# A change to a kernel

A Trainium2 kernel in raw Bass. Each change is traced through the code before it is run; then its result is given, and at the end why.

## The inputs

From the reference program:

~~~python
kernel_name = 'mk_audio_tower_d2_tok_audfeat256_r4_128345'
~~~

The reference program's inputs, by name, type and shape:

~~~text
x: float32 [8, 750, 64]
L0_tok_w_real: float32 [64, 64, 16]
L0_tok_w_imag: float32 [64, 64, 16]
L0_tok_phases: float32 [16]
L0_attn_Wk: float32 [64, 64]
L0_attn_bk: float32 [64]
L0_attn_Wq: float32 [64, 64]
L0_attn_bq: float32 [64]
L0_attn_Wv: float32 [64, 64]
L0_attn_bv: float32 [64]
L0_attn_Wr: float32 [64, 64]
L0_attn_br: float32 [64]
L0_ffn_w1s: float32 [255, 64]
L0_ffn_b1s: float32 [255]
L0_ffn_w2s: float32 [255, 64, 64]
L0_ffn_b2s: float32 [255, 64]
L1_attn_A_log: float32 [64, 16]
L1_attn_W_B: float32 [16, 64]
L1_attn_W_C: float32 [16, 64]
L1_attn_W_delta: float32 [64, 64]
L1_attn_b_delta: float32 [64]
L1_attn_D_param: float32 [64]
L1_ffn_router_w: float32 [8, 64]
L1_ffn_w1: float32 [8, 64, 64]
L1_ffn_b1: float32 [8, 64]
L1_ffn_w2: float32 [8, 64, 64]
L1_ffn_b2: float32 [8, 64]
~~~

## The kernel

This version passes the check below. Parts that the changes do not touch are left out, as marked.

~~~python
from contextlib import ExitStack
import numpy as np
import concourse.bass as bass
from concourse import mybir
F32 = mybir.dt.float32
BF16 = mybir.dt.bfloat16
I32 = mybir.dt.int32
ALU = mybir.AluOpType
ACT = mybir.ActivationFunctionType
AX = mybir.AxisListType.X
B, SIN, D = 8, 750, 64
TAPS = 16
S = SIN - TAPS + 1
J = 7
P = S // J
JA = 4
NA, NB = JA * P, (J - JA) * P
EPS = 1e-5
HEADS, DK = 8, 8
DEPTH = 8
NODES = 2 ** DEPTH - 1
INNER = 2 ** (DEPTH - 1) - 1
PRE = 32
SLOTS = 12
CH = SLOTS // 2
TILE = 128
NT = 78
ROW = 80
STATE = 16
EXPERTS = 8
BT = B * J
SW = S + 1
HALF = SW // 2
LANES = 16
assert (B * S + PRE * (TILE - 1)) // TILE <= NT
def after(step, times, names):
    return times * len(names) + names.index(step) + 1
def rounds(eng, body):
    for u in range(2):
        body(u, u, False)
    with eng.Fori(1, B // 2) as turn:
        for u in range(2):
            body(turn * 2 + u, u, True)
# ... lines 44 to 57 left out
def tiles(eng, seg, first, second=None):
    lo, hi = seg * SEGT, (seg + 1) * SEGT
    if second is None:
        first(lo, 0, seg > 0)
        first(lo + 1, 1, seg > 0)
        with eng.Fori(lo // 2 + 1, hi // 2) as turn:
            first(turn * 2, 0, True)
            first(turn * 2 + 1, 1, True)
        return
    first(lo, 0, seg > 0)
    first(lo + 1, 1, seg > 0)
    second(lo, 0, seg > 0)
    with eng.Fori(lo // 2 + 1, hi // 2) as turn:
        first(turn * 2, 0, True)
        second(turn * 2 - 1, 1, True)
        first(turn * 2 + 1, 1, True)
        second(turn * 2, 0, True)
    second(hi - 1, 1, True)
LN_VEC = ["sum", "mean", "centred", "square_sum", "normal"]
LN_ACT = ["square", "log", "rstd"]
# ... lines 78 to 81 left out
A3V = ["qt0", "qt1", "ctxm", "ksum", "krec", "mixn", "resid"]
A3A = ["et"]
T1P = ["xt", "st", "c0", "c1", "c2", "c3"]
SCP = ["xt", "z", "b0", "c0", "b1", "c1"]
SCA = ["xt0", "xt1", "z", "abs", "exp", "log", "b0", "c0", "b1", "c1"]
SCV = ["relu", "delta", "xd"]
FIV = ["skip", "h0", "h1"]
MOP = ["xt", "route", "ct"] + [f"{n}{g}" for g in range(4) for n in ("up", "rep")] + ["down"]
MOA = ["xt0", "xt1", "exp", "ct0", "ct1"] + [f"gelu{g}" for g in range(4)]
MOV = (["max", "sub", "sum", "rec", "prob", "top1", "eq1", "cand1", "first1", "hot1", "rest", "top2", "eq2", "cand2", "first2",
        "hot2", "both", "topsum", "guard", "guardrec", "kept", "comb"] + [f"gated{g}" for g in range(4)] + ["out"])
PREP_AT = {3: ["xt"], 6: ["z"], 15: ["b0", "c0", "b1", "c1"]}
CHUNKS = [(0, 2), (2, 4), (4, 6), (6, 7)]
T1A = ["xt0", "xt1", "s0", "s1", "s2", "s3"]
T1V = ["bit0", "bit1"] + [f"{n}{q}" for q in range(4) for n in ("pick", "hot")] + [f"lev{l}" for l in range(DEPTH)]
RK_ROWS = 37
RK_GROUPS = RK_ROWS + 4
SEG = 3
SEGT = NT // SEG
def program(nc, x, conv_r, conv_i, phase, att_k, att_qv, att_r, att_i, head_mask, ident, tree_1, tree_2, tree_b2,
            path, tri, tile_base, ssm_a, ssm_b, ssm_c, ssm_dt, ssm_bd, ssm_d, sel_d, sel_y,
            moe_r, moe_1, moe_2, moe_b2, sel_e, out):
    with ExitStack() as ctx:
        def sb(name, shape, dt=F32):
            return ctx.enter_context(nc.sbuf_tensor(name, shape, dt))
        def region(name, words):
            whole = sb(name, [128, words])
            def phase_buffers():
                at = [0]
                def take(shape, dt=F32):
                    n = int(np.prod(shape[1:]))
                    w = n if dt != BF16 else n // 2
                    ap = whole[0:shape[0], at[0]:at[0] + w]
                    at[0] += w
                    assert at[0] <= words, (name, at[0])
                    if dt != F32:
                        ap = ap.bitcast(dt)
                    if len(shape) == 3:
                        ap = ap.rearrange("p (a b) -> p a b", a=shape[1])
                    if len(shape) == 4:
                        ap = ap.rearrange("p (a b c) -> p a b c", a=shape[1], b=shape[2])
                    return ap
                return take
            return phase_buffers
        def sem(name):
            return ctx.enter_context(nc.semaphore(name))
        xi_dram = nc.dram_tensor("xi_dram", [B, S * D], F32, kind="Internal")
        sorted_dram = nc.dram_tensor("sorted_dram", [TILE * NT, ROW], F32, kind="Internal")
        y_dram = nc.dram_tensor("y_dram", [TILE * NT, D], F32, kind="Internal")
        ps = ctx.enter_context(nc.psum_tensor("ps", [128, 8, 512], F32))
# ... lines 132 to 140 left out
        front = region("front", 13900)
        take = front()
# ... lines 143 to 147 left out
        qsm = take([P, 2, BT]); qn = take([P, 2, J * D]); et = take([P, 2, J * D]); qt = take([D, 2, S])
        ctm = take([D, 2, D]); kr = take([D, 2, 2]); mixn = take([D, 2, D])
        take = front()
        rt = take([128, NT, ROW]); ys = take([128, NT, D])
        take = front()
        yg = take([P, BT, D])
        xe = take([65, 2, SW]); ct = take([EXPERTS, 2, SW]); gl = take([128, 2, SW])
        gs = take([128, 4, SW])
        mid = region("mid", 10600)
        take = mid()
        xt = take([65, 2, S]); bits = take([128, 2, S + 1], BF16)
        scr = take([P, 2, 2 * NODES]); pick = take([P, 2, J * NODES])
        take = mid()
        tot = take([P, PRE, BT + 1]); inc = take([P, PRE, BT + 1]); rank = take([P, BT, PRE]); gel = take([P, 2, BT, DEPTH])
        side = take([P, 6, BT]); cnt = take([P, 2, PRE]); cnti = take([P, PRE], I32); slf = take([P, 3, BT])
        cmp = take([1, NT, PRE]); pff = take([1, 2, NT])
        take = mid()
        zt = take([128, 2, 7 * 128]); zz = take([128, 2, 7 * 128])
        take = mid()
        asc = take([128, 8]); wb = take([128, 128]); wc = take([128, 128]); wdt = take([128, 128]); bdc = take([128, 1])
        dsc = take([128, 1]); seld = take([128, 8 * 128]); sely = take([128, 248])
        za = take([128, SW]); zb = take([128, SW]); zl = take([128, SW]); zr = take([128, SW]); yt = take([128, SW]); xp = take([P, J, 2, D])
        mor = take([D, EXPERTS]); mo1 = take([65, EXPERTS * D]); mo2 = take([128, 4 * D]); mob = take([EXPERTS, D])
        sele = take([EXPERTS, EXPERTS * D]); rankw = take([P, EXPERTS])
        small = [take([P, 2, J * EXPERTS]) for _ in range(12)]
        tiny = [take([P, 2, J]) for _ in range(10)]
        oo = take([P, 2, J * D])
        rear = region("rear", PRE * CH * D + PRE * D)
        take = rear()
        w2t = take([128, PRE * CH * D]); b2t = take([SLOTS, PRE * D])
        take = rear()
        xs = take([128, 2, SW]); dl = take([128, 2, SW]); xd = take([128, 2, SW]); brep = take([128, 2, SW]); crep = take([128, 2, SW])
        da = take([128, 2, SW]); xdb = take([128, 2, SW]); hs = take([128, 2, SW]); hc = take([128, 2, SW])
        block = ctx.enter_context(nc.Block())
        s_w = sem("weights_in"); s_cw = sem("conv_weights_in"); s_x = [sem("xw_in0"), sem("xw_in1")]
        s_ph = sem("phase_vec"); s_pha = sem("phase_act"); s_const = sem("constants_set")
        conv_done = sem("conv_done"); h_set = sem("h_set")
        ln_vec = [sem(f"ln{n}_vec") for n in range(4)]; ln_act = [sem(f"ln{n}_act") for n in range(4)]
        xi_out = [sem("xi_out0"), sem("xi_out1")]; xi_in = [sem("xi_in0"), sem("xi_in1")]
        a2p = sem("proj_pe"); a2v = sem("proj_vec"); a2a = sem("proj_act")
        a3p = sem("mix_pe"); a3v = sem("mix_vec"); a3a = sem("mix_act")
        s_sw = sem("scan_weights_in"); sset = sem("scan_const_set"); scp = sem("scan_prep_pe"); sca = sem("scan_prep_act"); scv = sem("scan_prep_vec")
        d_pe = sem("delta_spread"); x_pe = sem("xdelta_spread"); da_act = sem("decay"); xdb_vec = sem("drive"); scan_vec = sem("scanned")
        hc_pool = sem("read_out"); y_sum = sem("y_sum"); fiv = sem("scan_out_vec"); back_pe = sem("back_pe")
        mop = sem("expert_pe"); moa = sem("expert_act"); mov = sem("expert_vec"); hx_pool = sem("residual_pool"); row_out = [sem("row_out0"), sem("row_out1")]
        s_tw = sem("tree_weights_in"); row_set = sem("row_set"); tset = sem("tree_const_set")
        t1p = sem("score_pe"); t1a = sem("score_act"); t1v = sem("score_vec")
        rkv = sem("rank_vec"); rkp = sem("rank_pe"); rka = sem("rank_act")
# ... lines 196 to 199 left out
        def slot(b, u):
            return 8 * b + 16 - 8 * u
        def halves(ap):
            return ap.rearrange("p (n w) -> p n w", n=2)
        def v3(ap, j=J):
            return ap.rearrange("p (j d) -> p j d", j=j)
        @block.sync
        def _(sp):
# ... lines 208 to 210 left out
            def load_window(b, u, again):
                if again:
                    sp.wait_ge(conv_done, b - 1)
                sp.dma_start(xw[0:64, u, :], x[:, b, :]).then_inc(s_x[u], 16)
                sp.dma_start(xw[64:128, u, 0:SIN - 1], x[:, b, 1:SIN]).then_inc(s_x[u], 16)
            def store_xi(b, u, again):
                sp.wait_ge(ln_vec[0], after("normal", b, LN_VEC))
                sp.dma_start(xi_dram[b].rearrange("(p j d) -> p j d", p=P, j=J), xn[:, u, :, 0:D]).then_inc(xi_out[u], 16)
# ... lines 219 to 232 left out
            def load_xi(b, u, again):
                sp.wait_ge(xi_out[u], slot(b, u))
                if again:
                    sp.wait_ge(a3p, after("out", b - 2, A3P))
                sp.dma_start(xi[0:D, u, :], xi_dram[b].rearrange("(c s) -> c s", c=D)).then_inc(xi_in[u], 16)
            rounds(sp, load_xi)
            for n in range(SEG):
                sp.wait_ge(scattered, 16 * BT)
                sp.dma_start(rt[:, n * SEGT:(n + 1) * SEGT, :],
                             sorted_dram.ap().rearrange("(p g) w -> p g w", p=128)[:, n * SEGT:(n + 1) * SEGT, :]
                             ).then_inc(sorted_in[n], 16)
            for n in range(SEG):
                sp.wait_ge(y_act, (n + 1) * SEGT)
                sp.dma_start(y_dram.ap().rearrange("(p g) w -> p g w", p=128)[:, n * SEGT:(n + 1) * SEGT, :],
                             ys[:, n * SEGT:(n + 1) * SEGT, :]).then_inc(y_out, 16)
            sp.wait_ge(y_pe, NT)
            sp.wait_ge(z_act, NT)
            for dst, src in ((asc, ssm_a), (wb, ssm_b), (wc, ssm_c), (wdt, ssm_dt), (bdc, ssm_bd), (dsc, ssm_d), (seld, sel_d),
                             (sely, sel_y), (mor, moe_r), (mo1, moe_1), (mo2, moe_2), (mob, moe_b2), (sele, sel_e)):
                sp.dma_start(dst, src).then_inc(s_sw, 16)
            def store(b, u, again):
                sp.wait_ge(mov, after("out", b, MOV))
                sp.dma_start(out[b].rearrange("(p j) d -> p (j d)", j=J), oo[:, u, :]).then_inc(row_out[u], 16)
            rounds(sp, store)
            sp.wait_ge(row_out[0], slot(B - 2, 0))
            sp.wait_ge(row_out[1], slot(B - 1, 1))
        @block.gpsimd
        def _(pool):
            for dst, src in ((w1t, tree_1), (pth[:, 0:NODES], path), (trs, tri), (w2t, tree_2), (b2t, tree_b2), (base, tile_base)):
                pool.dma_start(dst[:, :], src).then_inc(s_tw, 16)
            pool.wait_ge(tset, 2)
            pool.dma_start(sorted_dram.ap().rearrange("(p g) w -> p g w", p=128),
                           zero[:, :].unsqueeze(1).broadcast_to([128, NT, ROW])).then_inc(zero_out, 16)
            def keep_rows(b, u, again):
                pool.wait_ge(ln_vec[1], after("normal", b, LN_VEC))
                pool.tensor_copy(rows[:, bass.ds(b * J, J), 0:D + 1], xn[:, u, :, :]).then_inc(row_set, 1)
            rounds(pool, keep_rows)
            pool.wait_ge(zero_out, 16)
            pool.wait_ge(row_set, B)
            pool.wait_ge(rkv, RK_ROWS)
            for i in range(BT):
                pool.indirect_dma_start(out=sorted_dram[:, :], out_offset=bass.IndirectOffsetOnAxis(ap=sli[:, 3, i:i + 1], axis=0),
                                        in_=rows[:, i, :], in_offset=None).then_inc(scattered, 16)
            def spread(g, u, again):
                if again:
                    pool.wait_ge(z_pe, g - 1)
                pool.tensor_tensor(zt[:, u, 512:768].rearrange("p (s d) -> p s d", s=4),
                                   rt[:, g, 76:80].unsqueeze(2).broadcast_to([128, 4, D]),
                                   rt[:, g, 0:D].unsqueeze(1).broadcast_to([128, 4, D]), ALU.mult).then_inc(z_pool, 1)
            for n in range(SEG):
                pool.wait_ge(sorted_in[n], 16)
                tiles(pool, n, spread)
            pool.wait_ge(y_out, 16 * SEG)
            for b in range(B):
                for i in range(b * J, (b + 1) * J):
                    pool.indirect_dma_start(out=yg[:, i, :], out_offset=None, in_=y_dram[:, :],
                                            in_offset=bass.IndirectOffsetOnAxis(ap=sli[:, 3, i:i + 1], axis=0)).then_inc(gathered[b], 16)
            for n in range(B // 2 * LANES):
                pool.wait_ge(scan_vec, n + 1)
                if n == 0:
                    pool.wait_ge(sca, after("c1", 0, SCA))
                elif n % LANES == 0:
                    pool.wait_ge(sca, after("c1", n // LANES, SCA))
                if n >= 2:
                    pool.wait_ge(y_sum, n - 1)
                pool.tensor_tensor(hc[:, n % 2, :], hs[:, n % 2, :], crep[:, n % LANES // 8, :], ALU.mult).then_inc(hc_pool, 1)
            def residual(b, u, again):
                pool.wait_ge(ln_vec[3], after("normal", b, LN_VEC))
                if again:
                    pool.wait_ge(row_out[u], slot(b - 2, u))
                pool.tensor_tensor(v3(oo[:, u, :]), v3(h[:, b, :]), xn[:, u, :, 0:D], ALU.add).then_inc(hx_pool, 1)
            rounds(pool, residual)
        @block.tensor
        def _(pe):
            pe.wait_ge(s_ph, 12)
            def conv(b, u, again):
                pe.wait_ge(s_x[u], 2 * slot(b, u))
                if again:
                    pe.wait_ge(h_set, b - 1)
                for j in range(J):
                    for k in range(TAPS // 2):
                        last = pe.matmul(ps[0:P, u, j * D:(j + 1) * D],
                                         xw[:, u, 2 * k + j:2 * k + j + J * (P - 1) + 1:J],
                                         weff[:, k * D:(k + 1) * D], start=(k == 0), stop=(k == TAPS // 2 - 1))
                last.then_inc(conv_done, 1)
# ... lines 318 to 410 left out
            def turn_round(g, u, again):
                pe.wait_ge(z_vec, g + 1)
                pe.wait_ge(z_pool, g + 1)
                if again:
                    pe.wait_ge(z_act, g - 1)
                pe.sem_inc(pe_gate)
                for c in range(7):
                    last = pe.transpose(ps[:, 2 * u + c // 4, (c % 4) * 128:(c % 4 + 1) * 128],
                                        zt[:, u, c * 128:(c + 1) * 128], idm[:, :])
                last.then_inc(z_pe, 1)
            def apply(g, u, again):
                pe.wait_ge(z_act, g + 1)
                if again:
                    pe.wait_ge(y_act, g - 1)
                pe.sem_inc(pe_gate)
                group = pe.value_load(pfi[0:1, bass.ds(g, 1)], min_val=0, max_val=PRE - 1)
                w2v = w2t[:, :].rearrange("p (g c d) -> p g c d", g=PRE, c=CH)
                for c in range(CH):
                    pe.matmul(ps[:, 4 + u, 0:D], zz[:, u, c * 128:(c + 1) * 128], w2v[:, group, c, :],
                              start=(c == 0), stop=False)
                pe.matmul(ps[:, 4 + u, 0:D], zz[0:SLOTS, u, 768:896], b2t[:, :].rearrange("p (g d) -> p g d", g=PRE)[:, group, :],
                          start=False, stop=True).then_inc(y_pe, 1)
            pe.wait_ge(rkv, RK_GROUPS)
            for n in range(SEG):
                pe.wait_ge(sorted_in[n], 16)
                tiles(pe, n, turn_round, apply)
            def prepare(q, part):
                u = q % 2
                if part == "xt":
                    pe.wait_ge(ln_vec[2], after("normal", 2 * q + 1, LN_VEC))
                    if q == 0:
                        pe.wait_ge(y_act, NT)
                        pe.wait_ge(s_sw, 16 * 13)
                    if q >= 2:
                        pe.wait_ge(fiv, after("h1", q - 2, FIV))
                    for j in range(J):
                        last = pe.transpose(ps[:, 6 + j // JA, (j % JA) * P:(j % JA + 1) * P], xp[:, j, :, :].rearrange("p b d -> p (b d)"), idm[0:P, 0:P])
                    last.then_inc(scp, 1)
                if part == "z":
                    pe.wait_ge(sca, after("xt1", q, SCA))
                    pe.wait_ge(sset, 1)
                    for n in range(2):
                        last = pe.matmul(ps[:, 6 + n, 0:HALF], wdt, xs[:, u, n * HALF:(n + 1) * HALF], start=True, stop=True)
                    last.then_inc(scp, 1)
                if part in ("b0", "c0", "b1", "c1"):
                    if part == "b0":
                        pe.wait_ge(sca, after("z", q, SCA))
                    else:
                        pe.wait_ge(sca, after({"c0": "b0", "b1": "c0", "c1": "b1"}[part], q, SCA))
                    r = 64 * int(part[1])
                    w = wb if part[0] == "b" else wc
                    for n in range(2):
                        last = pe.matmul(ps[:, 6 + n, 0:HALF], w[r:r + 64, :], xs[r:r + 64, u, n * HALF:(n + 1) * HALF],
                                         start=True, stop=True)
                    last.then_inc(scp, 1)
            for part in SCP:
                prepare(0, part)
            def sum_states(n):
                pe.wait_ge(hc_pool, n + 1)
                if n % LANES == 0 and n:
                    pe.wait_ge(fiv, after("skip", n // LANES - 1, FIV))
                for m in range(2):
                    last = pe.matmul(ps[:, 4 + m, 0:HALF], sely[:, 120 - 8 * (n % LANES):248 - 8 * (n % LANES)],
                                     hc[:, n % 2, m * HALF:(m + 1) * HALF], start=(n % LANES == 0), stop=(n % LANES == LANES - 1))
                last.then_inc(y_sum, 1)
            def back(q):
                pe.wait_ge(fiv, after("skip", q, FIV))
                if q < B // 2 - 1:
                    pe.wait_ge(sca, after("c1", q + 1, SCA))
                for j in range(J):
                    last = pe.transpose(ps[0:P, 6 + j // 4, (j % 4) * 128:(j % 4 + 1) * 128], yt[:, j:S:J], idm[:, :])
                last.then_inc(back_pe, 1)
            for q in range(B // 2):
                u = q % 2
                for k in range(LANES):
                    n = q * LANES + k
                    r, g = 64 * (k // 8), k % 8
                    if k == 0:
                        pe.wait_ge(scv, after("xd", q, SCV))
                    if n:
                        pe.wait_ge(da_act, n)
                    for m in range(2):
                        last = pe.matmul(ps[:, m, 0:HALF], seld[r:r + 64, g * 128:(g + 1) * 128], dl[r:r + 64, u, m * HALF:(m + 1) * HALF],
                                         start=True, stop=True)
                    last.then_inc(d_pe, 1)
                    if n:
                        pe.wait_ge(xdb_vec, n)
                    for m in range(2):
                        last = pe.matmul(ps[:, 2 + m, 0:HALF], seld[r:r + 64, g * 128:(g + 1) * 128], xd[r:r + 64, u, m * HALF:(m + 1) * HALF],
                                         start=True, stop=True)
                    last.then_inc(x_pe, 1)
                    if k:
                        sum_states(n - 1)
                    if q < B // 2 - 1 and k in PREP_AT:
                        for part in PREP_AT[k]:
# ... lines 506 to 557 left out
        def ln_act_steps(act, n, b, u):
            act.wait_ge(ln_vec[n], after("centred", b, LN_VEC))
            act.activation(sq[:, u, :], xc[:, u, :], ACT.Square).then_inc(ln_act[n], 1)
            act.wait_ge(ln_vec[n], after("square_sum", b, LN_VEC))
            act.activation(lv[:, u, :], vs[:, u, :], ACT.Ln, bias=eps[0:P, :], scale=1.0 / D).then_inc(ln_act[n], 1)
            act.wait_ge(ln_act[n], after("log", b, LN_ACT))
            act.activation(rs[:, u, :], lv[:, u, :], ACT.Exp, scale=-0.5).then_inc(ln_act[n], 1)
# ... lines 565 to 578 left out
        def _(act):
# ... lines 580 to 583 left out
            def conv_out(b, u, again):
                act.wait_ge(conv_done, b + 1)
                act.activation(h[:, b, :], ps[0:P, u, 0:448], ACT.Copy).then_inc(h_set, 1)
                ln_act_steps(act, 0, b, u)
            rounds(act, conv_out)
            def project(b, u, again):
                act.wait_ge(a2p, after("qv", b, A2P))
                if again:
                    act.wait_ge(a3p, after("ctx", b - 2, A3P))
                act.activation(qv[:, u, 0:512], ps[0:P, 2, :], ACT.Copy).then_inc(a2a, 1)
                act.activation(qv[:, u, 512:896], ps[0:P, 3, 0:384], ACT.Copy).then_inc(a2a, 1)
                act.wait_ge(a2v, after("nkmax", b, A2V))
                if again:
# ... lines 597 to 603 left out
            def mix(b, u, again):
                act.wait_ge(a3p, after("et", b, A3P))
                act.activation(et[:, u, :], ps[0:P, 4, 0:448], ACT.Copy).then_inc(a3a, 1)
            skewed(act, project, mix)
            def norm_tree(b, u, again):
                ln_act_steps(act, 1, b, u)
            def scores(b, u, again):
                act.wait_ge(t1p, after("xt", b, T1P))
                act.activation(xt[:, u, 0:NA], ps[0:D + 1, 0, 0:NA], ACT.Copy).then_inc(t1a, 1)
                act.activation(xt[:, u, NA:S], ps[0:D + 1, 1, 0:NB], ACT.Copy).then_inc(t1a, 1)
                for q, (lo, hi) in enumerate(CHUNKS):
                    act.wait_ge(t1p, after(f"c{q}", b, T1P))
                    if q >= 2:
                        act.wait_ge(t1v, after(f"pick{q - 2}", b, T1V))
                    elif not (not again and b == 0):
                        act.wait_ge(t1v, after(f"pick{q + 2}" if q == 0 else "pick3", b - 1, T1V))
                    n = (hi - lo) * NODES
                    act.activation(scr[:, q % 2, 0:n], ps[0:P, 4 + q % 2, 0:n], ACT.Copy).then_inc(t1a, 1)
            skewed(act, norm_tree, scores)
            act.wait_ge(t1v, after("lev7", B - 1, T1V))
# ... lines 624 to 626 left out
            def turned(g, u, again):
                act.wait_ge(z_pe, g + 1)
                if again:
                    act.wait_ge(y_pe, g - 1)
                act.activation(zz[:, u, :], ps[:, 2 * u:2 * u + 2, :].rearrange("p a c -> p (a c)")[:, 0:896], ACT.Copy).then_inc(z_act, 1)
            def result(g, u, again):
                act.wait_ge(y_pe, g + 1)
                act.activation(ys[:, g, :], ps[:, 4 + u, 0:D], ACT.Copy).then_inc(y_act, 1)
            for n in range(SEG):
                tiles(act, n, turned, result)
            def prepare(q, part):
                u = q % 2
                if part == "xt":
                    if q == 0:
                        act.wait_ge(s_sw, 16 * 13)
                        act.wait_ge(sset, 1)
                        act.activation(asc, asc, ACT.Exp).then_inc(sset, 1)
                    for b in (2 * q, 2 * q + 1):
                        ln_act_steps(act, 2, b, b % 2)
                    act.wait_ge(scp, after("xt", q, SCP))
                    dst = xs[:, u, 0:S].rearrange("c (p j) -> c j p", j=J)
                    act.activation(dst[:, 0:JA, :], ps[:, 6, 0:NA].rearrange("c (j p) -> c j p", p=P), ACT.Copy).then_inc(sca, 1)
                    act.activation(dst[:, JA:J, :], ps[:, 7, 0:NB].rearrange("c (j p) -> c j p", p=P), ACT.Copy).then_inc(sca, 1)
                if part == "z":
                    act.wait_ge(scp, after("z", q, SCP))
                    if q:
                        act.wait_ge(scv, after("relu", q - 1, SCV))
                    act.activation(halves(zb), ps[:, 6:8, 0:HALF], ACT.Identity, bias=bdc).then_inc(sca, 1)
                    act.wait_ge(sca, after("z", q, SCA))
                    act.activation(za, zb, ACT.Abs).then_inc(sca, 1)
                    act.wait_ge(sca, after("abs", q, SCA))
                    act.activation(za, za, ACT.Exp, scale=-1.0).then_inc(sca, 1)
                    act.wait_ge(sca, after("exp", q, SCA))
                    if q:
                        act.wait_ge(scv, after("delta", q - 1, SCV))
                    act.activation(zl, za, ACT.Ln, bias=1.0).then_inc(sca, 1)
                if part in ("b0", "c0", "b1", "c1"):
                    if part == "b0" and q:
                        act.wait_ge(xdb_vec, LANES * q)
                        act.wait_ge(hc_pool, LANES * q)
                    act.wait_ge(scp, after(part, q, SCP))
                    dst = (brep if part[0] == "b" else crep)[:, int(part[1]), :]
                    act.activation(halves(dst), ps[:, 6:8, 0:HALF], ACT.Copy).then_inc(sca, 1)
            for part in SCP:
                prepare(0, part)
            for q in range(B // 2):
                for k in range(LANES):
                    n = q * LANES + k
                    act.wait_ge(d_pe, n + 1)
                    if n >= 2:
                        act.wait_ge(scan_vec, n - 1)
                    if n == 0:
                        act.wait_ge(sset, 3)
                    act.activation(halves(da[:, n % 2, :]), ps[:, 0:2, 0:HALF], ACT.Exp, scale=asc[:, k % 8:k % 8 + 1]).then_inc(da_act, 1)
                    if q < B // 2 - 1 and k in PREP_AT:
                        for part in PREP_AT[k]:
                            prepare(q + 1, part)
            def first(b, u, again):
                act.wait_ge(mop, after("xt", b, MOP))
                act.activation(xe[:, u, 0:NA], ps[0:D + 1, 0, 0:NA], ACT.Copy).then_inc(moa, 1)
                act.activation(xe[:, u, NA:S], ps[0:D + 1, 1, 0:NB], ACT.Copy).then_inc(moa, 1)
                act.wait_ge(mov, after("sub", b, MOV))
                act.activation(small[1][:, u, :], small[0][:, u, :], ACT.Exp).then_inc(moa, 1)
                act.wait_ge(mop, after("ct", b, MOP))
                act.activation(ct[:, u, 0:NA], ps[0:EXPERTS, 0, 0:NA], ACT.Copy).then_inc(moa, 1)
                act.activation(ct[:, u, NA:S], ps[0:EXPERTS, 1, 0:NB], ACT.Copy).then_inc(moa, 1)
                for g in range(4):
                    act.wait_ge(mop, after(f"up{g}", b, MOP))
                    if g >= 2:
                        act.wait_ge(mov, after(f"gated{g - 2}", b, MOV))
                    act.activation(halves(gl[:, g % 2, :]), ps[:, 4:6, 0:HALF], ACT.Gelu).then_inc(moa, 1)
            def norm_moe(b, u, again):
                ln_act_steps(act, 3, b, u)
            skewed(act, norm_moe, first)
        @block.vector
        def _(dve):
# ... lines 703 to 716 left out
            dve.wait_ge(s_ph, 3)
            dve.scalar_tensor_tensor(ph[:, 2, :], ph[:, 1, :], -hi, ph[:, 0, :], ALU.mult, ALU.add).then_inc(s_ph, 1)
            dve.wait_ge(s_ph, 4)
            dve.scalar_tensor_tensor(ph[:, 2, :], ph[:, 1, :], -float(two_pi - hi), ph[:, 2, :], ALU.mult, ALU.add).then_inc(s_ph, 1)
# ... lines 721 to 729 left out
            def per_tap(row):
                return ph[:, row, :].unsqueeze(2).broadcast_to([128, 8, D])
# ... lines 732 to 736 left out
            def norm_conv(b, u, again):
                dve.wait_ge(h_set, b + 1)
                if again:
                    dve.wait_ge(xi_out[u], slot(b - 2, u))
                ln_vec_steps(dve, 0, b, u, xn[:, u, :, 0:D])
# ... lines 742 to 752 left out
                def heads(ap):
                    return ap.rearrange("p (j g k) -> p j g k", j=J, g=HEADS)
                def per_head(ap):
                    return ap.rearrange("p (j g) -> p j g", j=J)
# ... lines 757 to 785 left out
            def norm_tree(b, u, again):
                if again:
                    dve.wait_ge(t1p, after("xt", b - 2, T1P))
                    dve.wait_ge(row_set, b - 1)
                ln_vec_steps(dve, 1, b, u, xn[:, u, :, 0:D])
# ... lines 791 to 808 left out
            def step(ins):
                n_rk[0] += 1
                ins.then_inc(rkv, 1)
                dve.wait_ge(rkv, n_rk[0])
# ... lines 813 to 854 left out
            def spread(g, u, again):
                if again:
                    dve.wait_ge(z_pe, g - 1)
                dve.tensor_tensor(zt[:, u, 0:512].rearrange("p (s d) -> p s d", s=8),
                                  rt[:, g, 68:76].unsqueeze(2).broadcast_to([128, 8, D]),
                                  rt[:, g, 0:D].unsqueeze(1).broadcast_to([128, 8, D]), ALU.mult)
                dve.tensor_copy(zt[:, u, 768:768 + SLOTS], rt[:, g, 68:80]).then_inc(z_vec, 1)
            for n in range(SEG):
                dve.wait_ge(sorted_in[n], 16)
                tiles(dve, n, spread)
            def prepare(q, part):
                u = q % 2
                if part == "xt":
                    if q == 0:
                        dve.wait_ge(s_sw, 16 * 13)
                        dve.wait_ge(y_pe, NT)
                        dve.memset(xs[:, :, S:SW], 0.0).then_inc(sset, 1)
                        dve.wait_ge(sset, 2)
                        dve.tensor_scalar(asc, asc, -1.0, None, ALU.mult).then_inc(sset, 1)
                    for b in (2 * q, 2 * q + 1):
                        dve.wait_ge(gathered[b], 16 * J)
                        dve.tensor_tensor(h[:, b, :], yg[:, b * J:(b + 1) * J, :].rearrange("p j d -> p (j d)"), h[:, b, :],
                                          ALU.add).then_inc(h_tree, 1)
                    for b in (2 * q, 2 * q + 1):
                        dve.wait_ge(h_tree, b + 1)
                        if q:
                            dve.wait_ge(scp, after("xt", q - 1, SCP))
                        ln_vec_steps(dve, 2, b, b % 2, xp[:, :, b % 2, :])
                if part == "z":
                    dve.wait_ge(sca, after("z", q, SCA))
                    dve.tensor_scalar(zr, zb, 0.0, None, ALU.max).then_inc(scv, 1)
                    dve.wait_ge(scv, after("relu", q, SCV))
                    dve.wait_ge(sca, after("log", q, SCA))
                    if q >= 2:
                        dve.wait_ge(x_pe, LANES * (q - 1))
                    dve.tensor_tensor(dl[:, u, :], zr, zl, ALU.add).then_inc(scv, 1)
                    dve.wait_ge(scv, after("delta", q, SCV))
                    dve.tensor_tensor(xd[:, u, :], xs[:, u, :], dl[:, u, :], ALU.mult).then_inc(scv, 1)
            for part in SCP:
                prepare(0, part)
            for q in range(B // 2):
                for k in range(LANES):
                    n = q * LANES + k
                    dve.wait_ge(x_pe, n + 1)
                    if k % 8 == 0:
                        dve.wait_ge(sca, after(f"b{k // 8}", q, SCA))
                    if n >= 2:
                        dve.wait_ge(scan_vec, n - 1)
                    dve.tensor_tensor(halves(xdb[:, n % 2, :]), ps[:, 2:4, 0:HALF], halves(brep[:, k // 8, :]), ALU.mult).then_inc(xdb_vec, 1)
                    dve.wait_ge(xdb_vec, n + 1)
                    dve.wait_ge(da_act, n + 1)
                    if n >= 2:
                        dve.wait_ge(hc_pool, n - 1)
                    dve.tensor_tensor_scan(hs[:, n % 2, :], da[:, n % 2, :], xdb[:, n % 2, :], 0.0, ALU.mult, ALU.add).then_inc(scan_vec, 1)
                    if q < B // 2 - 1 and k in PREP_AT:
                        for part in PREP_AT[k]:
                            prepare(q + 1, part)
                dve.wait_ge(y_sum, LANES * (q + 1))
                if q:
                    dve.wait_ge(back_pe, q)
                dve.scalar_tensor_tensor(halves(yt), halves(xs[:, q % 2, :]), dsc, ps[:, 4:6, 0:HALF], ALU.mult, ALU.add).then_inc(fiv, 1)
                dve.wait_ge(back_pe, q + 1)
                for n, (lo, hi) in enumerate(((0, 4), (4, 7))):
                    hv = h[:, 2 * q:2 * q + 2, :].rearrange("p b (j d) -> p j b d", j=J)[:, lo:hi]
                    dve.tensor_tensor(hv, ps[0:P, 6 + n, 0:(hi - lo) * 128].rearrange("p (j b d) -> p j b d", b=2, d=D), hv,
                                      ALU.add).then_inc(fiv, 1)
            dve.wait_ge(fiv, after("h1", B // 2 - 1, FIV))
            for e in range(EXPERTS):
                dve.memset(rankw[:, e:e + 1], float(EXPERTS - e))
            dve.memset(xe[:, :, S:SW], 0.0)
            dve.memset(ct[:, :, S:SW], 0.0).then_inc(sset, 1)
            dve.wait_ge(sset, 4)
            def norm_moe(b, u, again):
                if again:
                    dve.wait_ge(mop, after("xt", b - 2, MOP))
                    dve.wait_ge(hx_pool, b - 1)
                elif b == 0:
                    dve.wait_ge(scp, after("xt", B // 2 - 1, SCP))
                ln_vec_steps(dve, 3, b, u, xn[:, u, :, 0:D])
            def first(b, u, again):
                e3 = [t[:, u, :].rearrange("p (j e) -> p j e", e=EXPERTS) for t in small]
                t2 = [t[:, u, :] for t in tiny]
                def wide(ap):
                    return ap.unsqueeze(2).broadcast_to([P, J, EXPERTS])
                rw = rankw[:, :].unsqueeze(1).broadcast_to([P, J, EXPERTS])
                lg = ps[0:P, 2, 0:J * EXPERTS].rearrange("p (j e) -> p j e", e=EXPERTS)
                def next_(name, ins):
                    ins.then_inc(mov, 1)
                    dve.wait_ge(mov, after(name, b, MOV))
# ... lines 944 to 955 left out
                next_("rest", dve.scalar_tensor_tensor(e3[6], e3[5], -2.0, e3[2], ALU.mult, ALU.add))
# ... lines 957 to 967 left out
                for g in range(4):
                    dve.wait_ge(moa, after(f"gelu{g}", b, MOA))
                    dve.wait_ge(mop, after(f"rep{g}", b, MOP))
                    dve.tensor_tensor(halves(gs[:, g, :]), halves(gl[:, g % 2, :]), ps[:, 6:8, 0:HALF], ALU.mult).then_inc(mov, 1)
                dve.wait_ge(mop, after("down", b, MOP))
                dve.wait_ge(hx_pool, b + 1)
                dve.tensor_tensor(oo[:, u, :], ps[0:P, 3, 0:448], oo[:, u, :], ALU.add).then_inc(mov, 1)
            skewed(dve, norm_moe, first)
def constants():
# ... lines 977 to 988 left out
    c["path"] = path
    tri = np.zeros((P, 2, P), np.float32)
    tri[:, 0, :] = np.triu(np.ones((P, P)), 1)
    tri[:, 1, :] = 1.0
    c["tri"] = tri.reshape(P, 2 * P)
    c["tile_base"] = (np.arange(NT, dtype=np.float32) * TILE).reshape(1, NT)
    sel_d = np.zeros((128, 8, 8, STATE), np.float32)
    for r in range(128):
        sel_d[r, (r % 64) // 8, r % 8, :] = 1.0
    c["sel_d"] = sel_d.reshape(128, 8 * 128)
    sel_y = np.zeros((128, 248), np.float32)
    for r in range(128):
        sel_y[r, 120 + r // STATE] = 1.0
    c["sel_y"] = sel_y
    c["sel_e"] = np.kron(np.eye(EXPERTS), np.ones((1, D))).astype(np.float32)
    return c
def layout(inputs):
# ... lines 1006 to 1008 left out
    for name, key in (("conv_r", "L0_tok_w_real"), ("conv_i", "L0_tok_w_imag")):
# ... lines 1010 to 1019 left out
        node[q] = ([2 ** s - 1 + (q >> (5 - s)) for s in range(6)] + [63 + 2 * q + s for s in range(2)]
                   + [127 + 4 * q + s for s in range(4)])
    w2 = g["L0_ffn_w2s"][node].reshape(PRE, CH, 2, D, D)
    a["tree_2"] = w2.transpose(2, 3, 0, 1, 4).reshape(128, PRE * CH * D)
    a["tree_b2"] = g["L0_ffn_b2s"][node].transpose(1, 0, 2).reshape(SLOTS, PRE * D)
    a["ssm_a"] = g["L1_attn_A_log"].reshape(8, 8 * STATE).T
    a["ssm_b"] = np.tile(g["L1_attn_W_B"].T, (2, 8))
    a["ssm_c"] = np.tile(g["L1_attn_W_C"].T, (2, 8))
    zero = np.zeros((D, D), np.float32)
    a["ssm_dt"] = np.block([[g["L1_attn_W_delta"].T, zero], [zero, g["L1_attn_W_delta"].T]])
    a["ssm_bd"] = np.tile(g["L1_attn_b_delta"], 2)[:, None]
    a["ssm_d"] = np.tile(g["L1_attn_D_param"], 2)[:, None]
    a["moe_r"] = g["L1_ffn_router_w"].T
    w1 = g["L1_ffn_w1"].transpose(1, 0, 2).reshape(D, EXPERTS * D)
    a["moe_1"] = np.concatenate([w1, g["L1_ffn_b1"].reshape(1, EXPERTS * D)])
    a["moe_2"] = g["L1_ffn_w2"].reshape(4, 128, D).transpose(1, 0, 2).reshape(128, 4 * D)
    a["moe_b2"] = g["L1_ffn_b2"]
    return a
_ORDER = ["x", "conv_r", "conv_i", "phase", "att_k", "att_qv", "att_r", "att_i", "head_mask", "ident", "tree_1",
          "tree_2", "tree_b2", "path", "tri", "tile_base", "ssm_a", "ssm_b", "ssm_c", "ssm_dt", "ssm_bd", "ssm_d",
          "sel_d", "sel_y", "moe_r", "moe_1", "moe_2", "moe_b2", "sel_e"]
def kernel(**inputs):
    import concourse.bacc as _bacc
    from concourse.bass_utils import run_bass_kernel_spmd as _run
    nc = _bacc.Bacc("TRN2", target_bir_lowering=False, num_devices=1)
    arrays = {**layout(inputs), **constants()}
    arrays = {name: np.ascontiguousarray(arrays[name]) for name in _ORDER}
    aps = [nc.dram_tensor(f"in_{name}", a.shape, mybir.dt.from_np(a.dtype), kind="ExternalInput").ap()
           for name, a in arrays.items()]
    out = nc.dram_tensor("out", (B, S, D), F32, kind="ExternalOutput").ap()
    program(nc, *aps, out)
    r = _run(nc, [{f"in_{name}": a for name, a in arrays.items()}], core_ids=[0])
    return r.results[0]["out"]
~~~

## The check

Each version is built for the chip and then run in the instruction-level simulator with its race detector on. The run must end, and the outputs must be finite and agree with the reference within bounds. A version can fail by a data race, a semaphore race, a deadlock, NaN or inf, wrong values, a read of memory that it has not written, or a refusal by the build. The simulator fills memory that was never written with NaN and refuses most reads of bytes that still belong to an earlier tile.

## Change 1, to the kernel above

~~~diff
--- before.py
+++ after.py
@@ -85,12 +85,14 @@
 SCP = ["xt", "z", "b0", "c0", "b1", "c1"]
 SCA = ["xt0", "xt1", "z", "abs", "exp", "log", "b0", "c0", "b1", "c1"]
 SCV = ["relu", "delta", "xd"]
+SPA = ["d1", "x1", "d2", "x2"]
+SPP = ["dr", "xr", "d3", "x3"]
 FIV = ["skip", "h0", "h1"]
 MOP = ["xt", "route", "ct"] + [f"{n}{g}" for g in range(4) for n in ("up", "rep")] + ["down"]
 MOA = ["xt0", "xt1", "exp", "ct0", "ct1"] + [f"gelu{g}" for g in range(4)]
 MOV = (["max", "sub", "sum", "rec", "prob", "top1", "eq1", "cand1", "first1", "hot1", "rest", "top2", "eq2", "cand2", "first2",
         "hot2", "both", "topsum", "guard", "guardrec", "kept", "comb"] + [f"gated{g}" for g in range(4)] + ["out"])
-PREP_AT = {3: ["xt"], 6: ["z"], 15: ["b0", "c0", "b1", "c1"]}
+PREP_AT = {2: ["xt"], 5: ["z", "split"], 15: ["b0", "c0", "b1", "c1"]}
 CHUNKS = [(0, 2), (2, 4), (4, 6), (6, 7)]
 T1A = ["xt0", "xt1", "s0", "s1", "s2", "s3"]
 T1V = ["bit0", "bit1"] + [f"{n}{q}" for q in range(4) for n in ("pick", "hot")] + [f"lev{l}" for l in range(DEPTH)]
@@ -151,9 +153,14 @@
         rt = take([128, NT, ROW]); ys = take([128, NT, D])
         take = front()
         yg = take([P, BT, D])
+        take = front()
+        take([P, BT, D])
+        stk = take([96, 2, 4, 2 * SW], BF16)
+        take = front()
+        take([P, BT, D])
         xe = take([65, 2, SW]); ct = take([EXPERTS, 2, SW]); gl = take([128, 2, SW])
         gs = take([128, 4, SW])
-        mid = region("mid", 10600)
+        mid = region("mid", 10960)
         take = mid()
         xt = take([65, 2, S]); bits = take([128, 2, S + 1], BF16)
         scr = take([P, 2, 2 * NODES]); pick = take([P, 2, J * NODES])
@@ -164,8 +171,8 @@
         take = mid()
         zt = take([128, 2, 7 * 128]); zz = take([128, 2, 7 * 128])
         take = mid()
-        asc = take([128, 8]); wb = take([128, 128]); wc = take([128, 128]); wdt = take([128, 128]); bdc = take([128, 1])
-        dsc = take([128, 1]); seld = take([128, 8 * 128]); sely = take([128, 248])
+        asc = take([128, 8]); wb = take([128, 256]); wc = take([128, 256]); wdt = take([128, 128]); bdc = take([128, 1])
+        dsc = take([128, 1]); seld = take([96, 4 * 128], BF16); rest = take([128, 2, SW]); sely = take([128, 248])
         za = take([128, SW]); zb = take([128, SW]); zl = take([128, SW]); zr = take([128, SW]); yt = take([128, SW]); xp = take([P, J, 2, D])
         mor = take([D, EXPERTS]); mo1 = take([65, EXPERTS * D]); mo2 = take([128, 4 * D]); mob = take([EXPERTS, D])
         sele = take([EXPERTS, EXPERTS * D]); rankw = take([P, EXPERTS])
@@ -176,7 +183,7 @@
         take = rear()
         w2t = take([128, PRE * CH * D]); b2t = take([SLOTS, PRE * D])
         take = rear()
-        xs = take([128, 2, SW]); dl = take([128, 2, SW]); xd = take([128, 2, SW]); brep = take([128, 2, SW]); crep = take([128, 2, SW])
+        xs = take([128, 2, SW]); dx = take([128, 2, SW]); part3 = take([128, 3, 2, SW], BF16); brep = take([128, 2, SW]); crep = take([128, 2, SW])
         da = take([128, 2, SW]); xdb = take([128, 2, SW]); hs = take([128, 2, SW]); hc = take([128, 2, SW])
         block = ctx.enter_context(nc.Block())
         s_w = sem("weights_in"); s_cw = sem("conv_weights_in"); s_x = [sem("xw_in0"), sem("xw_in1")]
@@ -186,7 +193,8 @@
         xi_out = [sem("xi_out0"), sem("xi_out1")]; xi_in = [sem("xi_in0"), sem("xi_in1")]
         a2p = sem("proj_pe"); a2v = sem("proj_vec"); a2a = sem("proj_act")
         a3p = sem("mix_pe"); a3v = sem("mix_vec"); a3a = sem("mix_act")
-        s_sw = sem("scan_weights_in"); sset = sem("scan_const_set"); scp = sem("scan_prep_pe"); sca = sem("scan_prep_act"); scv = sem("scan_prep_vec")
+        s_sw = sem("scan_weights_in"); sset = sem("scan_const_set"); spa = sem("parts_act"); spp = sem("parts_pool"); stk_in = [sem("stacked0"), sem("stacked1")]; s_sel = sem("selectors_in")
+        scp = sem("scan_prep_pe"); sca = sem("scan_prep_act"); scv = sem("scan_prep_vec")
         d_pe = sem("delta_spread"); x_pe = sem("xdelta_spread"); da_act = sem("decay"); xdb_vec = sem("drive"); scan_vec = sem("scanned")
         hc_pool = sem("read_out"); y_sum = sem("y_sum"); fiv = sem("scan_out_vec"); back_pe = sem("back_pe")
         mop = sem("expert_pe"); moa = sem("expert_act"); mov = sem("expert_vec"); hx_pool = sem("residual_pool"); row_out = [sem("row_out0"), sem("row_out1")]
@@ -247,9 +255,18 @@
                              ys[:, n * SEGT:(n + 1) * SEGT, :]).then_inc(y_out, 16)
             sp.wait_ge(y_pe, NT)
             sp.wait_ge(z_act, NT)
-            for dst, src in ((asc, ssm_a), (wb, ssm_b), (wc, ssm_c), (wdt, ssm_dt), (bdc, ssm_bd), (dsc, ssm_d), (seld, sel_d),
+            for dst, src in ((asc, ssm_a), (wb, ssm_b), (wc, ssm_c), (wdt, ssm_dt), (bdc, ssm_bd), (dsc, ssm_d),
                              (sely, sel_y), (mor, moe_r), (mo1, moe_1), (mo2, moe_2), (mob, moe_b2), (sele, sel_e)):
                 sp.dma_start(dst, src).then_inc(s_sw, 16)
+            for q in range(B // 2):
+                if q >= 2:
+                    sp.wait_ge(x_pe, LANES * (q - 1))
+                sp.wait_ge(spa, after("x2", q, SPA))
+                sp.wait_ge(spp, after("x3", q, SPP))
+                for r in range(4):
+                    for i in range(3):
+                        sp.dma_start(stk[32 * i:32 * i + 32, q % 2, r, :],
+                                     part3[32 * r:32 * r + 32, i, :, :].rearrange("p a w -> p (a w)")).then_inc(stk_in[q % 2], 16)
             def store(b, u, again):
                 sp.wait_ge(mov, after("out", b, MOV))
                 sp.dma_start(out[b].rearrange("(p j) d -> p (j d)", j=J), oo[:, u, :]).then_inc(row_out[u], 16)
@@ -283,10 +300,21 @@
                 pool.wait_ge(sorted_in[n], 16)
                 tiles(pool, n, spread)
             pool.wait_ge(y_out, 16 * SEG)
+            pool.wait_ge(y_pe, NT)
+            pool.wait_ge(z_act, NT)
+            pool.dma_start(seld, sel_d).then_inc(s_sel, 16)
             for b in range(B):
                 for i in range(b * J, (b + 1) * J):
                     pool.indirect_dma_start(out=yg[:, i, :], out_offset=None, in_=y_dram[:, :],
                                             in_offset=bass.IndirectOffsetOnAxis(ap=sli[:, 3, i:i + 1], axis=0)).then_inc(gathered[b], 16)
+            def split(q):
+                for k, name in enumerate(("d1", "x1")):
+                    pool.wait_ge(spa, after(name, q, SPA))
+                    pool.tensor_tensor(rest[:, k, :], dx[:, k, :], part3[:, 0, k, :], ALU.subtract).then_inc(spp, 1)
+                for k, name in enumerate(("d2", "x2")):
+                    pool.wait_ge(spa, after(name, q, SPA))
+                    pool.tensor_tensor(part3[:, 2, k, :], rest[:, k, :], part3[:, 1, k, :], ALU.subtract).then_inc(spp, 1)
+            split(0)
             for n in range(B // 2 * LANES):
                 pool.wait_ge(scan_vec, n + 1)
                 if n == 0:
@@ -296,6 +324,8 @@
                 if n >= 2:
                     pool.wait_ge(y_sum, n - 1)
                 pool.tensor_tensor(hc[:, n % 2, :], hs[:, n % 2, :], crep[:, n % LANES // 8, :], ALU.mult).then_inc(hc_pool, 1)
+                if n % LANES == 6 and n // LANES < B // 2 - 1:
+                    split(n // LANES + 1)
             def residual(b, u, again):
                 pool.wait_ge(ln_vec[3], after("normal", b, LN_VEC))
                 if again:
@@ -440,7 +470,7 @@
                     pe.wait_ge(ln_vec[2], after("normal", 2 * q + 1, LN_VEC))
                     if q == 0:
                         pe.wait_ge(y_act, NT)
-                        pe.wait_ge(s_sw, 16 * 13)
+                        pe.wait_ge(s_sw, 16 * 12)
                     if q >= 2:
                         pe.wait_ge(fiv, after("h1", q - 2, FIV))
                     for j in range(J):
@@ -457,10 +487,9 @@
                         pe.wait_ge(sca, after("z", q, SCA))
                     else:
                         pe.wait_ge(sca, after({"c0": "b0", "b1": "c0", "c1": "b1"}[part], q, SCA))
-                    r = 64 * int(part[1])
-                    w = wb if part[0] == "b" else wc
+                    w = (wb if part[0] == "b" else wc)[:, 128 * int(part[1]):128 * int(part[1]) + 128]
                     for n in range(2):
-                        last = pe.matmul(ps[:, 6 + n, 0:HALF], w[r:r + 64, :], xs[r:r + 64, u, n * HALF:(n + 1) * HALF],
+                        last = pe.matmul(ps[:, 6 + n, 0:HALF], w, xs[:, u, n * HALF:(n + 1) * HALF],
                                          start=True, stop=True)
                     last.then_inc(scp, 1)
             for part in SCP:
@@ -484,19 +513,21 @@
                 u = q % 2
                 for k in range(LANES):
                     n = q * LANES + k
-                    r, g = 64 * (k // 8), k % 8
+                    sel = seld[:, k % 4 * 128:(k % 4 + 1) * 128]
                     if k == 0:
-                        pe.wait_ge(scv, after("xd", q, SCV))
+                        pe.wait_ge(stk_in[u], 16 * 12 * (q // 2 + 1))
+                    if n == 0:
+                        pe.wait_ge(s_sel, 16)
                     if n:
                         pe.wait_ge(da_act, n)
                     for m in range(2):
-                        last = pe.matmul(ps[:, m, 0:HALF], seld[r:r + 64, g * 128:(g + 1) * 128], dl[r:r + 64, u, m * HALF:(m + 1) * HALF],
+                        last = pe.matmul(ps[:, m, 0:HALF], sel, stk[:, u, k // 4, m * HALF:(m + 1) * HALF],
                                          start=True, stop=True)
                     last.then_inc(d_pe, 1)
                     if n:
                         pe.wait_ge(xdb_vec, n)
                     for m in range(2):
-                        last = pe.matmul(ps[:, 2 + m, 0:HALF], seld[r:r + 64, g * 128:(g + 1) * 128], xd[r:r + 64, u, m * HALF:(m + 1) * HALF],
+                        last = pe.matmul(ps[:, 2 + m, 0:HALF], sel, stk[:, u, k // 4, SW + m * HALF:SW + (m + 1) * HALF],
                                          start=True, stop=True)
                     last.then_inc(x_pe, 1)
                     if k:
@@ -638,7 +669,7 @@
                 u = q % 2
                 if part == "xt":
                     if q == 0:
-                        act.wait_ge(s_sw, 16 * 13)
+                        act.wait_ge(s_sw, 16 * 12)
                         act.wait_ge(sset, 1)
                         act.activation(asc, asc, ACT.Exp).then_inc(sset, 1)
                     for b in (2 * q, 2 * q + 1):
@@ -660,6 +691,15 @@
                     if q:
                         act.wait_ge(scv, after("delta", q - 1, SCV))
                     act.activation(zl, za, ACT.Ln, bias=1.0).then_inc(sca, 1)
+                if part == "split":
+                    if q:
+                        act.wait_ge(stk_in[(q - 1) % 2], 16 * 12 * ((q - 1) // 2 + 1))
+                    for k, name in enumerate(("delta", "xd")):
+                        act.wait_ge(scv, after(name, q, SCV))
+                        act.activation(part3[:, 0, k, :], dx[:, k, :], ACT.Copy).then_inc(spa, 1)
+                    for k, name in enumerate(("dr", "xr")):
+                        act.wait_ge(spp, after(name, q, SPP))
+                        act.activation(part3[:, 1, k, :], rest[:, k, :], ACT.Copy).then_inc(spa, 1)
                 if part in ("b0", "c0", "b1", "c1"):
                     if part == "b0" and q:
                         act.wait_ge(xdb_vec, LANES * q)
@@ -667,7 +707,7 @@
                     act.wait_ge(scp, after(part, q, SCP))
                     dst = (brep if part[0] == "b" else crep)[:, int(part[1]), :]
                     act.activation(halves(dst), ps[:, 6:8, 0:HALF], ACT.Copy).then_inc(sca, 1)
-            for part in SCP:
+            for part in ("xt", "z", "split", "b0", "c0", "b1", "c1"):
                 prepare(0, part)
             for q in range(B // 2):
                 for k in range(LANES):
@@ -866,7 +906,7 @@
                 u = q % 2
                 if part == "xt":
                     if q == 0:
-                        dve.wait_ge(s_sw, 16 * 13)
+                        dve.wait_ge(s_sw, 16 * 12)
                         dve.wait_ge(y_pe, NT)
                         dve.memset(xs[:, :, S:SW], 0.0).then_inc(sset, 1)
                         dve.wait_ge(sset, 2)
@@ -885,11 +925,11 @@
                     dve.tensor_scalar(zr, zb, 0.0, None, ALU.max).then_inc(scv, 1)
                     dve.wait_ge(scv, after("relu", q, SCV))
                     dve.wait_ge(sca, after("log", q, SCA))
-                    if q >= 2:
-                        dve.wait_ge(x_pe, LANES * (q - 1))
-                    dve.tensor_tensor(dl[:, u, :], zr, zl, ALU.add).then_inc(scv, 1)
+                    if q:
+                        dve.wait_ge(spp, after("xr", q - 1, SPP))
+                    dve.tensor_tensor(dx[:, 0, :], zr, zl, ALU.add).then_inc(scv, 1)
                     dve.wait_ge(scv, after("delta", q, SCV))
-                    dve.tensor_tensor(xd[:, u, :], xs[:, u, :], dl[:, u, :], ALU.mult).then_inc(scv, 1)
+                    dve.tensor_tensor(dx[:, 1, :], xs[:, u, :], dx[:, 0, :], ALU.mult).then_inc(scv, 1)
             for part in SCP:
                 prepare(0, part)
             for q in range(B // 2):
@@ -992,10 +1032,10 @@
     tri[:, 1, :] = 1.0
     c["tri"] = tri.reshape(P, 2 * P)
     c["tile_base"] = (np.arange(NT, dtype=np.float32) * TILE).reshape(1, NT)
-    sel_d = np.zeros((128, 8, 8, STATE), np.float32)
-    for r in range(128):
-        sel_d[r, (r % 64) // 8, r % 8, :] = 1.0
-    c["sel_d"] = sel_d.reshape(128, 8 * 128)
+    sel_d = np.zeros((96, 4, 8, STATE), np.float32)
+    for r in range(96):
+        sel_d[r, (r % 32) // 8, r % 8, :] = 1.0
+    c["sel_d"] = sel_d.reshape(96, 4 * 128)
     sel_y = np.zeros((128, 248), np.float32)
     for r in range(128):
         sel_y[r, 120 + r // STATE] = 1.0
@@ -1023,9 +1063,10 @@
     a["tree_2"] = w2.transpose(2, 3, 0, 1, 4).reshape(128, PRE * CH * D)
     a["tree_b2"] = g["L0_ffn_b2s"][node].transpose(1, 0, 2).reshape(SLOTS, PRE * D)
     a["ssm_a"] = g["L1_attn_A_log"].reshape(8, 8 * STATE).T
-    a["ssm_b"] = np.tile(g["L1_attn_W_B"].T, (2, 8))
-    a["ssm_c"] = np.tile(g["L1_attn_W_C"].T, (2, 8))
     zero = np.zeros((D, D), np.float32)
+    for name, key in (("ssm_b", "L1_attn_W_B"), ("ssm_c", "L1_attn_W_C")):
+        w = np.tile(g[key].T, (1, 8))
+        a[name] = np.block([[w, np.zeros_like(w)], [np.zeros_like(w), w]])
     a["ssm_dt"] = np.block([[g["L1_attn_W_delta"].T, zero], [zero, g["L1_attn_W_delta"].T]])
     a["ssm_bd"] = np.tile(g["L1_attn_b_delta"], 2)[:, None]
     a["ssm_d"] = np.tile(g["L1_attn_D_param"], 2)[:, None]
~~~

### Trace

1. The diff, hunk by hunk.
 - Step lists: adds `SPA` (d1, x1, d2, x2) and `SPP` (dr, xr, d3, x3). `PREP_AT` moves "xt" from 3 to 2 and "z" from 6 to 5, and adds "split" at 5.
 - front region: new `stk` [96,2,4,1472] bf16 beside `yg`. `xe`, `ct`, `gl`, `gs` come from a fresh take past `yg`.
 - mid region: 10600 to 10960 words; `wb` and `wc` 256 wide, `seld` bf16 [96,512], new `rest`.
 - rear region: `dl`, `xd` become single `dx`, plus `part3` bf16.
 - Semaphores: `spa`, `spp`, `stk_in[2]`, `s_sel`.
 - Sync: 12 weight loads, then 12 stacking DMAs per q.
 - Pool: `seld` load, `split(0)`, and `split(n // LANES + 1)` after lane 6.
 - PE: count 12, full-height b/c matmuls, bf16 selector matmuls from `stk` into banks 0 to 3.
 - Act: count 12, "split" branch. DVE: count 12, `dx` with a `spp` wait.
 - Host: `sel_d` 96 x 512, `ssm_b` and `ssm_c` block matrices.

2. Do the regions hold their takes? S = 735, SW = 736, P = 105.
 - front: yg 3584 + stk 11776/2 = 5888 gives 9472. With xe, ct, gl, gs it is 3584 + 7360 = 10944. Both are under 13900.
 - mid: 8+256+256+128+1+1+256+1472+248 = 2626; five row buffers add 3680, xp 896, mor 8, mo1 512, mo2 256, mob 64, sele 512, rankw 8, small 1344, tiny 140, oo 896, total 10942 of 10960.
 - rear: eight buffers of 1472 plus 2208 gives 13984 of 14336.
 The asserts hold. Growth overall is 1440 bytes per partition; the full total includes left-out lines and cannot be formed.

3. Is the weight count right? The tuple now holds asc, wb, wc, wdt, bdc, dsc, sely, mor, mo1, mo2, mob, sele: 12. All three waits use `16 * 12`. `seld` has its own `s_sel`, waited at n == 0 by PE. It casts F32 to bf16 in a DMA issued from gpsimd, which the Trainium skill's page "DMA: Bandwidth & Descriptors" permits on that path only. Values 0 and 1 survive the cast.

4. Does the selector pick the same channels? Formerly lane k read rows 64*(k//8) + 8*(k%8) = 8k onward. Now `stk[:, u, k // 4, ...]` holds partitions 32*(k//4) onward three times, and `(r % 32) // 8` matches k % 4, giving 8k again. For k = 13 that is group 3, selector 1, row 96+8 = 104 = 8*13. The three parts sum in the K = 96 contraction. The b/c block matrices put zeros against the other half's rows, so the result is unchanged for finite `xs`.

5. Is `stk` written while `rt` or `ys` is still live? Words 3584 to 9472 cover both. The stacking DMAs wait `spp` x3, which pool reaches only after `pool.wait_ge(y_out, 16 * SEG)`; sync itself waited `y_pe` and `z_act` for NT. The first readers and writers are behind it. At the far end, `xe` is cleared after the last h1, which follows every x matmul. These lines close the overlap.

6. Are `seld` and `rest` clear of `zt` and `zz`? `seld` sits at words 650 to 906 and `rest` at 906 to 2378. Pool waits `y_pe` and `z_act` for NT before either write, so both old readers are done.

7. Are the single buffers reused safely? DVE rewrites `dx` after `spp` xr of q-1, and pool's two subtractions waited `spa` d1 and x1, so act's reads are also done. Act rewrites `part3[:, 0]` after `stk_in[(q-1)%2]` reaches 192*((q-1)//2+1), all 12 DMAs landed. Pool rereads its own `rest` only after `spa` d2, which act issues after `spp` dr, so the Pool write is complete. `stk` slot reuse at q = 2 waits `x_pe` 16, and PE had waited 192 on that semaphore first, so increments of q = 0 and q = 2 do not mix.

8. Does the first split get through? Act's order is xt, z, split. In split it waits `scv` delta (2) and xd (3), which DVE gives in prepare(0,"z"), then increments `spa` to 1 and 2. Pool is in `split(0)` directly after issuing the gathers, raises `spp` to 1 and 2, act raises `spa` to 3 and 4, pool raises `spp` to 4. Sync stacks q = 0 and PE starts lane 0. No cycle here.

9. Does the in-loop split get through for q = 0, where act and pool sit at different lane numbers? Act at k = 5 first issues the `Exp` for n = 5, so `da_act` becomes 6. It then runs prepare(1,"z") and prepare(1,"split"). DVE at its own k = 5 finishes scan 5 and supplies `scv` delta and xd; its `spp` xr wait for q-1 = 0 is 2, already met. Act's wait on `stk_in[0]` for 192 is met. Act raises `spa` to 5 and 6, and next stands at `act.wait_ge(spp, after("dr", 1, SPP))`, which is 4*1+0+1 = 5. `spp` stands at 4.

10. Who raises `spp` to 5? Only pool's `split(1)`, reached through `if n % LANES == 6 and n // LANES < B // 2 - 1`. It stands after the `hc` product of n = 6, whose iteration opens with `pool.wait_ge(scan_vec, n + 1)`, that is 7. Scan 6 on DVE stands behind `dve.wait_ge(da_act, n + 1)`, again 7. `da_act` 7 is the increment on act's `Exp` for k = 6, which act's stream places after prepare at k = 5. Act is still inside that prepare. The chain is closed: act needs `spp` 5, pool needs `scan_vec` 7, DVE needs `da_act` 7, act must first leave the split.

11. Could another line break the cycle? `spp` is incremented nowhere else, and `da_act` only in that `Exp`. PE can issue lane 6's spread with `da_act` 6, but that does not raise `da_act`. Act's queue is in order by the Trainium skill's PSUM page (ScalarE, VectorE, GpSimdE strict FIFO), so the lane 6 `Exp` cannot pass the waiting instruction. The stop does not depend on timing.

12. Does moving "xt" to k = 2 add trouble? PE still waits `fiv` h1 of q-2, guarding banks 6 and 7 and, through `scp`, the reused `xs` half. `back`'s placement is left out, but that wait covers its result's reads.

13. Weighing: layouts, counts, selector arithmetic and reuse guards hold as printed. The certain fault is the lane mismatch, act's split at lane 5 against pool's split after lane 6, first met at q = 0. The forecast is a run that stops with act, pool and DVE each waiting on the next, before any later output.

Verdict before the run: it deadlocks (chance of passing: 3 in 100).

### Result

The version deadlocked.

~~~text
DeadlockException: Deadlock detected!
simulate(): machine quiescent with 42 timeline(s) still parked — deadlock:
  core 0 I-216: parked on SemWait { wait: SyncWait { sync_type: semaphore, id: 129, ant_name: Some("parts_act"), wait_mode: sem_ge_imm, wait_value: Some(8), wait_reg: None }, receive_overhead_ns: 0 }
  core 0 I-3087: parked on SemWait { wait: SyncWait { sync_type: semaphore, id: 139, ant_name: Some("decay"), wait_mode: sem_ge_imm, wait_value: Some(7), wait_reg: None }, receive_overhead_ns: 29 }
  core 0 I-4825: parked on SemWait { wait: SyncWait { sync_type: semaphore, id: 130, ant_name: Some("parts_pool"), wait_mode: sem_ge_imm, wait_value
~~~

## Trying a fix

Step 10 found it. Its `decay` 7 is I-3087's wait, DVE's for scan 6. I-216's `parts_act` 8 is sync's x2 wait for q = 1; the `parts_pool` value is cut off. Pool must split after lane 5, whose inputs exist before act's split.

~~~diff
--- before.py
+++ after.py
@@ -325,5 +325,5 @@
                     pool.wait_ge(y_sum, n - 1)
                 pool.tensor_tensor(hc[:, n % 2, :], hs[:, n % 2, :], crep[:, n % LANES // 8, :], ALU.mult).then_inc(hc_pool, 1)
-                if n % LANES == 6 and n // LANES < B // 2 - 1:
+                if n % LANES == 5 and n // LANES < B // 2 - 1:
                     split(n // LANES + 1)
             def residual(b, u, again):
~~~

Pool's product n = 5 needs `scan_vec` 6 and `y_sum` 4. Scan 5 needs `da_act` 6, which act has raised before its split, and PE has summed state 3 at lane 4. Pool then answers `d1` and `x1`, so act leaves for lane 6. Every split wait stays in place, and no count or space total moves. What remains is a fault hidden behind the stop, such as in left-out lines or the region overlaps; that risk looks modest. Chance of passing: 88 in 100.

The patched version passed the check.

The run confirms that the wait circle is gone and that no second fault shows in the simulator; the patched version was not run on a chip. The patch cures the fault, and gives up Pool's product of n = 6 ahead of the split. "Pool must split" is too strong: act's "split" could move to lane 6. "DVE's" is unproven: PE's `pe.wait_ge(da_act, n)` at n = 7 is parked at the same count.

## Why change 1 failed

The rule comes from the code: a wait is met only if the increment that it needs does not itself stand behind that wait, and in-order engine queues, by the Trainium skill's PSUM page, let nothing pass. Before the change, nothing that act's preparation inside the lanes needed from Pool stood behind a later `Exp` of act, so the next `Exp` always followed. The circle rests on no timing, so a chip would hang too (not run).

The trace in hindsight. The forecast was right, by the real cause. Steps 9 and 10 decided it, and they hold. The region sums 10942, 10944 and 13984, the offsets 650, 906 and 2378, and the counts 12 and 192 recount correctly. Step 12 rested partly on left-out lines, the placement of `back`. The trace named no second fault. The patched version keeps the layouts, the bf16 stack and the selector matmuls, so its run supports steps 2 to 7, in the simulator only.

To carry over. When a multi-step exchange between two in-order engines is inserted into a software pipeline, compare the lane at which each side takes part: a wait placed at lane 5 must not need a partner that acts only after lane 6's work from the waiting engine.
